# A change to a kernel

A Trainium2 kernel in raw Bass. Each change is traced through the code before it is run; then its result is given, and at the end why.

## The inputs

From the reference program:

~~~python
kernel_name = 'mk_dlrm_tower_d1_rec_r8_e086f3'
~~~

The reference program's inputs, by name, type and shape:

~~~text
dense_ctx: float32 [512, 16]
ids: int32 [512, 39]
tbl_0: float32 [125000, 16]
tbl_1: float32 [12500, 16]
tbl_2: float32 [12500, 16]
tbl_3: float32 [12500, 16]
tbl_4: float32 [1000, 16]
tbl_5: float32 [12500, 16]
tbl_6: float32 [1000, 16]
tbl_7: float32 [12500, 16]
tbl_8: float32 [125000, 16]
tbl_9: float32 [1250, 16]
tbl_10: float32 [1000, 16]
tbl_11: float32 [12500, 16]
tbl_12: float32 [1250, 16]
tbl_13: float32 [1250, 16]
tbl_14: float32 [1250, 16]
tbl_15: float32 [125000, 16]
tbl_16: float32 [1250, 16]
tbl_17: float32 [1250, 16]
tbl_18: float32 [1000, 16]
tbl_19: float32 [1250, 16]
tbl_20: float32 [1000, 16]
tbl_21: float32 [12500, 16]
tbl_22: float32 [12500, 16]
tbl_23: float32 [1250, 16]
tbl_24: float32 [1000, 16]
tbl_25: float32 [1250, 16]
tbl_26: float32 [12500, 16]
tbl_27: float32 [1000, 16]
tbl_28: float32 [1000, 16]
tbl_29: float32 [12500, 16]
tbl_30: float32 [12500, 16]
tbl_31: float32 [1250, 16]
tbl_32: float32 [12500, 16]
tbl_33: float32 [1000, 16]
tbl_34: float32 [12500, 16]
tbl_35: float32 [1000, 16]
tbl_36: float32 [12500, 16]
tbl_37: float32 [125000, 16]
tbl_38: float32 [1250, 16]
W_top1: float32 [400, 512]
b_top1: float32 [512]
W_top2: float32 [512, 256]
b_top2: float32 [256]
W_top3: float32 [256, 1]
L0_rec_f0: float32 [1521, 128]
L0_rec_f1: float32 [4992, 128]
L0_rec_f2: float32 [4992, 128]
~~~

## The kernel

This version passes the check below. Parts that the changes do not touch are left out, as marked.

~~~python
from contextlib import ExitStack
import numpy as np
import concourse.bass as bass
from concourse import mybir
BATCH, FIELDS, DIM, CROSS, CONTEXT = 512, 39, 16, 128, 16
HIDDEN1, HIDDEN2 = 512, 256
P = 128
GROUPS = P // FIELDS
GF = GROUPS * FIELDS
SPT = P // DIM
SPS = SPT * GROUPS
TILES = BATCH // SPT
STEPS = -(-TILES // GROUPS)
LAST_TILES = TILES - (STEPS - 1) * GROUPS
SHIFTS = (FIELDS + 1) // 2
PAIR_CHUNKS = -(-SHIFTS // GROUPS)
AGAIN = PAIR_CHUNKS * GROUPS - 1
FCOLS = FIELDS + 1
YF = 4
Y_CHUNKS = -(-FIELDS // YF)
Y_BANKS = 5
W1_BEGUN = 5
FIRST_CHUNKS = 3
FIRST_PARTS = [0, 3, 6, SPT]
FIRST_COLS = GROUPS * DIM
WARM_UP = 19
SHIFTED = (FIELDS + PAIR_CHUNKS - 1) * GROUPS
S_BUFS = (PAIR_CHUNKS + 1) * GROUPS * P // BATCH
W2_FIELDS = 3
MLP_LOADS = 12
# ... lines 31 to 33 left out
INIT_V, INIT_G, MULT_V, ADD_V, ADD_G = range(5)
KIND = [INIT_V, INIT_G, MULT_V, ADD_V, ADD_G, MULT_V, ADD_V, ADD_G, MULT_V, ADD_V]
SLOT = {c: i for i, c in enumerate(c for c in range(Y_CHUNKS) if KIND[c] in (ADD_V, ADD_G))}
def chunk_fields(c):
    return min(YF, FIELDS - c * YF)
PRODUCTS = sum(k != MULT_V for k in KIND)
PRODUCTS_TO = [sum(k != MULT_V for k in KIND[:c + 1]) for c in range(Y_CHUNKS)]
V_STEPS = [chunk_fields(c) if KIND[c] == MULT_V else 1 if KIND[c] == ADD_V else 0
           for c in range(Y_CHUNKS)]
V_OPS_TO = [sum(V_STEPS[:c + 1]) for c in range(Y_CHUNKS)]
V_OPS = V_OPS_TO[-1]
G_OPS_TO = [sum(k == ADD_G for k in KIND[:c + 1]) for c in range(Y_CHUNKS)]
G_OPS = G_OPS_TO[-1]
AT_ROWS = 2
AT_MULTIPLY = [2, 3, 5, 8, 11, 14, 17]
AT_SUM = [7, 10, 13, 16, 19, 22, 25]
AT_R0 = 29
AT_ROWS_FIRST = 16
AT_MULTIPLY_FIRST = [18, 20, 21, 22, 24, 25, 26]
AT_SUM_FIRST = [21, 22, 23, 25, 26, 27, 28]
AT_MULTIPLY_SECOND = [7, 9, 11, 13, 15, 17, 19]
AT_SUM_SECOND = [10, 13, 15, 17, 19, 21, 24]
FIRST_ADDS_AT = {5: 4, 8: 7}
AT_EXPAND = 2
TILE_ROWS_AT = {2: 1, 4: 2}
TILE_SPREAD_AT = {2: 1, 11: 2}
TILE_SPREAD_ON_AT = {3: 1, 12: 2}
TILE_PAIRS_AT = {3: 1, 12: 2}
TILE_PAIRS_ON_AT = {4: 1, 13: 2}
TILE_SUMS_AT = {6: 1, 15: 2}
TILE_SUMS_ON_AT = {7: 1, 17: 2}
def w1_piece(i):
    return slice(i * YF * CROSS, min((i + 1) * YF, FIELDS) * CROSS)
def multiplies_at(s):
    if isinstance(s, int) and s < 2:
        return AT_MULTIPLY_SECOND if s else AT_MULTIPLY_FIRST
    return AT_MULTIPLY
def rows_at(s):
    return AT_ROWS_FIRST if isinstance(s, int) and s == 0 else AT_ROWS
def is_first(s):
    return isinstance(s, int) and s == 0
def sums_at(s):
    if isinstance(s, int) and s < 2:
        return AT_SUM_SECOND if s else AT_SUM_FIRST
    return AT_SUM
PAIR_BUFS = 3
GATHERS_BEGUN = 4
TAKEN_FROM = 3
FIRST_DIAG = 3
GATHERS_AT = [(4, 5), (6,), (7,), (0,), (1, 2), (3,)]
FIRST_GATHERS_AT = [
    [[(1, tuple(range(SPT)))], [], [(2, (0, 1, 2, 3))], [(2, (4, 5))], [(2, (6, 7))], []],
    [[(3, (0, 1))], [(3, (2, 3))], [(3, (4, 5))], [(3, (6, 7))], [(4, (0, 1))], [(4, (2, 3))]],
]
AT_FOLD, AT_X2 = 2, 3
AT_S = 8
FIRST_S_AT = {25: 0, 28: 1}
R1_LATE = 2
H1_ON_POOL = 3
def program(nc, ids, offsets, table, identity, spread, w0_upper, w0_lower, w1, w2, dense, wt1,
            wt1_context, bt1, wt2, bt2, wt3, out):
    f32, f32r, i32 = mybir.dt.float32, mybir.dt.float32r, mybir.dt.int32
    ALU, ACT, AX = mybir.AluOpType, mybir.ActivationFunctionType, mybir.AxisListType
    ctx = ExitStack()
    with ctx:
        def sb(name, shape, dtype):
            return ctx.enter_context(nc.sbuf_tensor(name, shape, dtype))
        def ps(name):
            return ctx.enter_context(nc.psum_tensor(name, [P, 512], f32))
        def sem(name):
            return ctx.enter_context(nc.semaphore(name))
# ... lines 105 to 111 left out
        with ExitStack() as until_layer_2:
            w1_lo = until_layer_2.enter_context(
                nc.sbuf_tensor("w1_lo", [P, FIELDS * CROSS], f32r))
        with ExitStack() as until_w2_rounded:
            w2_raw = until_w2_rounded.enter_context(
                nc.sbuf_tensor("w2_raw", [P, FIELDS * CROSS], f32))
# ... lines 118 to 124 left out
        wt3_sb = sb("wt3_sb", [P, HIDDEN2 // P], f32)
        bt1_sb = sb("bt1_sb", [P, HIDDEN1 // P], f32)
        bt2_sb = sb("bt2_sb", [P, HIDDEN2 // P], f32)
# ... lines 128 to 131 left out
        x0_rows = sb("x0_rows", [P, 2, GROUPS, FCOLS], f32)
# ... lines 133 to 141 left out
        with ExitStack() as until_rounded:
            S = until_rounded.enter_context(nc.sbuf_tensor("S", [P, FCOLS, BATCH], f32))
# ... lines 144 to 155 left out
        with ExitStack() as early:
            def sb_early(name, shape, dtype):
                return early.enter_context(nc.sbuf_tensor(name, shape, dtype))
# ... lines 159 to 162 left out
        h2 = acc_v
# ... lines 164 to 170 left out
        LAYER_FIELDS = 2 * cols + 2
        y_sb = y_row[0:1, :]
        y_ps = [ps(f"y_ps{i}") for i in range(Y_BANKS)]
        rows_ps = ps("rows_ps")
        x1_ps = ps("x1_ps")
        s_ps = ps("s_ps")
        h_ps, h2_ps, r2_ps = [rows_ps, x1_ps, y_ps[1], y_ps[2]], y_ps[3:], y_ps[0]
        scratch = [nc.dram_tensor(f"x0_scratch{i}", [FIELDS + AGAIN, GROUPS * P], f32).ap()
                   for i in range(2)]
        first_ids_loaded, ids_loaded = sem("first_ids_loaded"), sem("ids_loaded")
        w0_loaded = sem("w0_loaded")
# ... lines 182 to 197 left out
        x0_loaded = sem("x0_loaded")
# ... lines 199 to 202 left out
        ones_set = sem("ones_set")
# ... lines 204 to 208 left out
        rows_copied = sem("rows_copied")
# ... lines 210 to 212 left out
        x1_lo_ready = sem("x1_lo_ready")
        r0_ready = sem("r0_ready")
# ... lines 215 to 228 left out
        h1_made, h2_made, y_made = sem("h1_made"), sem("h2_made"), sem("y_made")
# ... lines 230 to 232 left out
        h2_ready = [sem("h2_by_scalar"), sem("h2_by_vector")]
        y_ready, out_written = sem("y_ready"), sem("out_written")
        def loads_to(s):
            return s * 2 * 16 - 16
        def gathers_to(par, pair):
            return (pair + par) * SPT * 16
        def tile_parts(s):
            return s + GROUPS
        def writes_to(par, pair):
            return (pair + par) * 2 * 16
        def pair_rows(c):
            return GF
        def wait(engine, semaphore, value):
            if not isinstance(value, int) or value > 0:
                engine.wait_ge(semaphore, value)
        def y_bank(c):
            return y_ps[c % Y_BANKS]
        def rep_bank(t):
            return (y_ps[0] if t == 0 else s_ps)[0:GF, 0:P]
        def shifted_place(c):
            if c < FIRST_CHUNKS:
                return s_ps[0:GF, (c + 1) * P:(c + 2) * P]
            return rows_ps[0:GF, (c - FIRST_CHUNKS) * P:(c - FIRST_CHUNKS + 1) * P]
        def wait_chunk_used(engine, c, n):
            if KIND[c] == MULT_V:
                wait(engine, v_op, n * V_OPS + V_OPS_TO[c])
            else:
                wait(engine, prod_ready, n * PRODUCTS + PRODUCTS_TO[c])
        def tiles_of(s):
            return LAST_TILES if isinstance(s, int) and s == STEPS - 1 else GROUPS
        def has(s, ahead):
            return not isinstance(s, int) or s + ahead < STEPS
        def run_steps(engine, step, last_pairs=1):
            step(0, 0, 0)
            step(1, 1, 0)
            with engine.Fori(1, STEPS // 2 - last_pairs) as k:
                step(k * 2, 0, k)
                step(k * 2 + 1, 1, k)
            for s in range(STEPS - 2 * last_pairs, STEPS):
                step(s, s % 2, s // 2)
        block = ctx.enter_context(nc.Block())
        @block.sync
        def _(sp):
# ... lines 276 to 287 left out
            def load_later():
                for dst, src in ((wt1_sb[:, :, :], wt1), (wt2_sb[:, :, :], wt2),
                                 (wt3_sb[:, :], wt3), (bt1_sb[:, :], bt1), (bt2_sb[:, :], bt2),
                                 (w2_whole[:, :], w2[:, 0:W2_WHOLE * CROSS])):
                    sp.dma_start(dst, src).then_inc(mlp_loaded, 16)
                for i in range(3):
                    rows = slice(i * CONTEXT, (i + 1) * CONTEXT)
                    sp.dma_start(wt1_context_raw[rows, :], wt1_context).then_inc(mlp_loaded, 16)
                    sp.dma_start(dense_raw[rows, :], dense).then_inc(mlp_loaded, 16)
            def to_scratch(s, par, pair):
                sp.wait_ge(gather_done[par], gathers_to(par, pair))
                sp.sem_inc(sp_waits_over, 1)
                if not isinstance(s, int) or s > 2:
                    sp.wait_ge(x0_loaded, loads_to(s - 2))
                for w, fields in enumerate((FIELDS, AGAIN)):
                    written = bass.AP(tensor=scratch[par].tensor, offset=w * FIELDS * GROUPS * P,
                                      ap=[[GROUPS * P, fields], [P, GROUPS], [1, P]])
                    sp.dma_start(written, gathered[0:fields * GROUPS, par, :]).then_inc(
                        scratch_written[par], 16)
# ... lines 307 to 323 left out
            def to_scratch_and_back(s, par, pair):
                to_scratch(s, par, pair)
                back(s, par, pair)
            def diag(s, par, pair, samples=range(SPT)):
                sp.wait_ge(rows_copied, tile_parts(s))
                sp.sem_inc(sp_waits_over, 1)
                wait(sp, s_made, (s - 1) * GROUPS)
                sp.sem_inc(sp_waits_over, 1)
                for b in samples:
                    rows = slice(b * DIM, (b + 1) * DIM)
                    sp.dma_start(x0_diag[rows, par, :, b * FCOLS:(b + 1) * FCOLS],
                                 x0_rows[rows, par, :, :]).then_inc(diag_loaded[par], 16)
            sp.wait_ge(diag_cleared, 1)
            to_scratch(1, 1, 0)
# ... lines 338 to 341 left out
            to_scratch_and_back(2, 0, 1)
            diag(2, 0, 1)
            to_scratch_and_back(3, 1, 1)
            load_later()
            with sp.Fori(2, STEPS // 2) as k:
                diag(k * 2 - 1, 1, k - 1)
                to_scratch_and_back(k * 2, 0, k)
# ... lines 349 to 353 left out
            for i in range(len(W2_LOADS) - 1):
                cols = slice(W2_LOADS[i] * W2_FIELDS * CROSS, W2_LOADS[i + 1] * W2_FIELDS * CROSS)
                sp.dma_start(w2_raw[:, cols], w2[:, cols]).then_inc(w2_loaded[i], 16)
            sp.wait_ge(y_ready, 1)
            sp.dma_start(out, y_sb[:, :]).then_inc(out_written, 16)
            sp.wait_ge(out_written, 16)
        @block.gpsimd
        def _(gp):
            def take_rows(s, par, pair):
                wait(gp, gather_done[par], gathers_to(par, pair - 1))
                gp.sem_inc(waits_over, 1)
                nc.gpsimd.tensor_copy(
                    rows_now[:, par, :],
                    rows_sb[:, bass.ds(s * SPT, SPT)]).then_inc(rows_taken, 1)
# ... lines 368 to 381 left out
            def add(s, par, t, c):
                n, tp = s * GROUPS + t, (par * GROUPS + t) % 2
                width = chunk_fields(c) * CROSS
                gp.wait_ge(prod_ready, n * PRODUCTS + PRODUCTS_TO[c])
                wait(gp, g_op, n * G_OPS + G_OPS_TO[c] - 1)
                nc.gpsimd.tensor_tensor(acc_g[:, tp, 0:width], acc_g[:, tp, 0:width],
                                        prod[:, SLOT[c], 0:width], ALU.add).then_inc(g_op, 1)
# ... lines 389 to 431 left out
        def _(act):
            def copy_rows(s, par, pair):
                tiles = tiles_of(s)
                act.wait_ge(transposed, s)
                wait(act, v_op, (s - 1) * GROUPS * V_OPS)
                wait(act, diag_loaded[par], pair * SPT * 16)
                nc.scalar.activation(
                    x0_rows[:, par, 0:tiles, 0:FIELDS],
                    rows_ps[:, 0:GF].rearrange("p (f t) -> p t f", t=GROUPS)[:, 0:tiles, :],
                    ACT.Copy).then_inc(rows_copied, 1)
            def round_x1(s, par):
                width = tiles_of(s) * P
                act.wait_ge(pairs_used, s * PAIR_CHUNKS)
                nc.scalar.activation(x1_hi[:, par, 0:width], x1_ps[:, 0:width],
                                     ACT.Copy).then_inc(x1_hi_ready, 1)
            def copy_rep(t):
                act.wait_ge(x0_spread, t * 3 + (1 if t == 0 else 2))
                wait(act, first_pairs, t * 2)
                nc.scalar.activation(first_rep, rep_bank(t), ACT.Copy).then_inc(rep_ready, 1)
            def copy_tile_rows(t):
                act.wait_ge(transposed_first, t + 1)
                nc.scalar.activation(x0_rows[:, 0, t, 0:FIELDS],
                                     x1_ps[:, GROUPS * P:GROUPS * P + FIELDS],
                                     ACT.Copy).then_inc(rows_copied, 1)
            def round_tile(t):
                act.wait_ge(first_summed, t + 1)
                cols = slice(t * P, (t + 1) * P)
                nc.scalar.activation(x1_hi[:, 0, cols], x1_ps[:, cols],
                                     ACT.Copy).then_inc(x1_hi_ready, 1)
            def copy_s(s, t):
                n = s * GROUPS + t
                act.wait_ge(s_made, n + 1)
                nc.scalar.activation(
                    S[:, :, bass.ds(s * SPS + t * SPT, SPT)],
                    s_ps[:, 0:SPT * FCOLS].rearrange("p (b f) -> p f b", f=FCOLS),
                    ACT.Copy).then_inc(s_copied, 1)
            def multiply(s, par, t, c):
                n, tp = s * GROUPS + t, (par * GROUPS + t) % 2
# ... lines 470 to 486 left out
            def step(s, par, pair):
                if not is_first(s):
                    act.wait_ge(rows_copied, tile_parts(s))
                for t in range(tiles_of(s)):
                    if is_first(s):
                        act.wait_ge(rows_copied, t + 1)
                    for c in range(Y_CHUNKS):
                        at = t * Y_CHUNKS + c
                        if KIND[c] != MULT_V:
                            multiply(s, par, t, c)
                        if is_first(s):
                            if at + W1_BEGUN < Y_CHUNKS:
                                round_w1(at + W1_BEGUN)
                            if at in TILE_ROWS_AT:
                                copy_tile_rows(TILE_ROWS_AT[at])
                            if at in TILE_SPREAD_AT:
                                copy_rep(TILE_SPREAD_AT[at])
                            if at in TILE_SUMS_ON_AT:
                                round_tile(TILE_SUMS_ON_AT[at])
                        if has(s, 1):
# ... lines 507 to 519 left out
            def round_w1(i):
                cols = w1_piece(i)
                act.wait_ge(w1_loaded[i], 16)
                nc.scalar.activation(w1_hi[:, cols], w1_raw[:, cols],
                                     ACT.Copy).then_inc(w1_hi_ready, 1)
            copy_rep(0)
            act.wait_ge(ones_set, 1)
            copy_tile_rows(0)
            round_w1(0)
            round_w1(1)
            round_tile(0)
            for i in range(2, W1_BEGUN):
                round_w1(i)
            run_steps(act, step)
            def round_w2(i):
                cols = slice(i * W2_FIELDS * CROSS, (i + 1) * W2_FIELDS * CROSS)
                if i in W2_LOADS:
                    act.wait_ge(w2_loaded[W2_LOADS.index(i)], 16)
                nc.scalar.activation(w2_hi[:, cols], w2_raw[:, cols],
                                     ACT.Copy).then_inc(w2_hi_ready, 1)
            act.wait_ge(mlp_loaded, MLP_LOADS * 16)
            nc.scalar.activation(wt1_context_parts[:, :], wt1_context_raw[:, :],
                                 ACT.Copy).then_inc(context_rounded, 1)
            nc.scalar.activation(dense_parts[:, :], dense_raw[:, :],
                                 ACT.Copy).then_inc(context_rounded, 1)
# ... lines 545 to 556 left out
            act.wait_ge(mlp_loaded, MLP_LOADS * 16)
            act.wait_ge(s_used, LAYER_FIELDS)
            nc.scalar.activation(wt2_hi, wt2_sb[:, :, :], ACT.Copy).then_inc(wt_hi_ready, 1)
            nc.scalar.activation(wt1_hi, wt1_sb[:, 2, :], ACT.Copy).then_inc(wt_hi_ready, 1)
            act.wait_ge(r2_made, 1)
            nc.scalar.activation(r2_hi, r2_ps[:, :], ACT.Copy).then_inc(r2_hi_ready, 1)
            for m in range(HIDDEN1 // P):
                act.wait_ge(h1_made, m + 1)
                nc.scalar.activation(h1_hi[:, m, :], h_ps[m][:, :], ACT.Relu,
                                     bias=bt1_sb[:, m:m + 1]).then_inc(h1_hi_ready, 1)
            act.wait_ge(h2_made, 1)
            nc.scalar.activation(h2[:, 0, :], h2_ps[0][:, :], ACT.Relu,
                                 bias=bt2_sb[:, 0:1]).then_inc(h2_ready[0], 1)
        @block.vector
        def _(dve):
            def multiply_pairs(s, par, c):
                width, rows, buf = tiles_of(s) * P, pair_rows(c), c % PAIR_BUFS
                begin = c * GROUPS * P
                shifted = x0_shifted[0:rows, begin:begin + width]
                if isinstance(s, int) and s == 1 and c < FIRST_CHUNKS:
                    dve.wait_ge(x0_first_loaded, 2 * 16)
                else:
                    dve.wait_ge(x0_loaded, loads_to(s))
                if c >= PAIR_BUFS:
                    dve.wait_ge(pairs_used, (s - 1) * PAIR_CHUNKS + c - PAIR_BUFS + 1)
                elif isinstance(s, int) and s == 1:
                    dve.wait_ge(first_summed, GROUPS)
                else:
                    dve.wait_ge(pairs_used, (s - 2) * PAIR_CHUNKS + max(
                        i for i in range(PAIR_CHUNKS) if i % PAIR_BUFS == c) + 1)
                nc.vector.tensor_tensor(pairs[0:rows, buf, 0:width], x0_rep[0:rows, 0:width],
                                        shifted, ALU.mult).then_inc(pairs_ready, 1)
            def expand_tile(t):
                begin, end = FIRST_PARTS[t], FIRST_PARTS[t + 1]
                dve.wait_ge(first_done[t], (end - begin) * 16)
                shape = [GF, end - begin, GROUPS, DIM]
                into = by_tile[:, begin * FIRST_COLS:end * FIRST_COLS]
                rows = first_gathered[:, begin * DIM:end * DIM]
                nc.vector.tensor_tensor(
                    into.rearrange("p (g j d) -> p g j d", g=end - begin, j=GROUPS),
                    rows.rearrange("p (g d) -> p g d", d=DIM).unsqueeze(2).to_broadcast(shape),
                    group_mask.unsqueeze(1).unsqueeze(3).to_broadcast(shape),
                    ALU.mult).then_inc(by_tile_ready, 1)
            def multiply_tile(t, begin, end):
                dve.wait_ge(rep_ready, t + 1)
                dve.wait_ge(x0_spread, t * 3 + (2 if begin == 0 else 3))
                wait(dve, first_summed, t)
                bank = s_ps[0:GF, P:4 * P] if begin == 0 else rows_ps[0:GF, :]
                count = end - begin
                nc.vector.tensor_tensor(
                    pairs_flat[:, begin * P:end * P].rearrange("p (c w) -> p c w", w=P),
                    bank.rearrange("p (c w) -> p c w", w=P),
                    first_rep.unsqueeze(1).to_broadcast([GF, count, P]),
                    ALU.mult).then_inc(first_pairs, 1)
            def rest_of_tile(t):
                cols = slice(t * P, (t + 1) * P)
                dve.wait_ge(x1_hi_ready, t + 1)
                nc.vector.tensor_tensor(x1_lo[:, 0, cols], x1_ps[:, cols], x1_hi[:, 0, cols],
                                        ALU.subtract).then_inc(x1_lo_ready, 1)
            def sum_tile(t):
                nc.vector.tensor_reduce(
                    r0[:, t * SPT:(t + 1) * SPT],
                    x1_ps[:, t * P:(t + 1) * P].rearrange("p (b d) -> p b d", d=DIM),
                    axis=AX.X, op=ALU.add).then_inc(r0_ready, 1)
            def rest_of_x1(s, par):
                width = tiles_of(s) * P
                dve.wait_ge(x1_hi_ready, tile_parts(s))
                nc.vector.tensor_tensor(x1_lo[:, par, 0:width], x1_ps[:, 0:width],
                                        x1_hi[:, par, 0:width], ALU.subtract).then_inc(x1_lo_ready, 1)
            def sum_x1(s, par):
                tiles = tiles_of(s)
                nc.vector.tensor_reduce(
                    r0[:, bass.ds(s * SPS, tiles * SPT)],
                    x1_ps[:, 0:tiles * P].rearrange("p (b d) -> p b d", d=DIM),
                    axis=AX.X, op=ALU.add).then_inc(r0_ready, 1)
            def steps_on(lane, c):
                before = max((i for i in range(c) if V_STEPS[i]), default=None)
                if before is None:
                    return 0
                done = lane + 1 if KIND[before] == MULT_V else 1
                return V_OPS_TO[before] - V_STEPS[before] + done
# ... lines 638 to 655 left out
            def add_product(c):
                width = chunk_fields(c) * CROSS
                dve.wait_ge(prod_ready, PRODUCTS_TO[c])
                wait(dve, g_op, G_OPS_TO[c] - 1)
                nc.vector.tensor_tensor(acc_g[:, 0, 0:width], acc_g[:, 0, 0:width],
                                        prod[:, SLOT[c], 0:width], ALU.add).then_inc(g_op, 1)
            def merge(n, tp):
                dve.wait_ge(v_op, (n + 1) * V_OPS)
                dve.wait_ge(g_op, (n + 1) * G_OPS)
                nc.vector.tensor_tensor(acc_v[:, tp, :], acc_v[:, tp, :], acc_g[:, tp, :],
                                        ALU.add).then_inc(folded, 1)
            def fold(n, tp):
                dve.wait_ge(folded, n * 2 + 1)
                nc.vector.tensor_tensor(acc_v[:, tp, 0:2 * CROSS], acc_v[:, tp, 0:2 * CROSS],
                                        acc_v[:, tp, 2 * CROSS:4 * CROSS], ALU.add).then_inc(folded, 1)
            def make_x2(n, tp):
                dve.wait_ge(folded, n * 2 + 2)
                wait(dve, s_made, n - 1)
                nc.vector.tensor_tensor(x2[:, tp, :], acc_v[:, tp, 0:CROSS],
                                        acc_v[:, tp, CROSS:2 * CROSS], ALU.add).then_inc(x2_ready, 1)
            def rest_of_w1(i):
                cols = w1_piece(i)
                dve.wait_ge(w1_hi_ready, i + 1)
                nc.vector.tensor_tensor(w1_lo[:, cols], w1_raw[:, cols], w1_hi[:, cols],
                                        ALU.subtract).then_inc(w1_lo_ready, 1)
            def step(s, par, pair):
                if not is_first(s):
                    dve.wait_ge(rows_copied, tile_parts(s))
                for t in range(tiles_of(s)):
                    if is_first(s):
                        dve.wait_ge(rows_copied, t + 1)
                    for c in range(Y_CHUNKS):
# ... lines 688 to 690 left out
                        if is_first(s):
# ... lines 692 to 696 left out
                                multiply_tile(TILE_PAIRS_AT[at], 0, FIRST_CHUNKS)
                            if at in TILE_PAIRS_ON_AT:
                                multiply_tile(TILE_PAIRS_ON_AT[at], FIRST_CHUNKS, PAIR_CHUNKS)
                            if at in FIRST_ADDS_AT:
                                add_product(FIRST_ADDS_AT[at])
                            if at in TILE_SUMS_ON_AT:
                                rest_of_tile(TILE_SUMS_ON_AT[at])
                                sum_tile(TILE_SUMS_ON_AT[at])
                        n, before = s * GROUPS + t, (par * GROUPS + t + 1) % 2
                        if c == AT_FOLD and (t or not isinstance(s, int) or s):
                            fold(n - 1, before)
                        if c == AT_X2 and (t or not isinstance(s, int) or s):
                            make_x2(n - 1, before)
                        if has(s, 1):
                            if at in multiplies_at(s):
                                multiply_pairs(s + 1, 1 - par, multiplies_at(s).index(at))
                            if at == sums_at(s)[-1]:
                                rest_of_x1(s + 1, 1 - par)
                            if at == AT_R0:
                                sum_x1(s + 1, 1 - par)
                    merge(n, (par * GROUPS + t) % 2)
            nc.vector.memset(x0_rows[:, :, :, FIELDS:FCOLS], 1.0).then_inc(ones_set, 1)
            nc.vector.memset(x0_diag[:, :, :, :], 0.0).then_inc(diag_cleared, 1)
            dve.wait_ge(spread_loaded, 16)
            expand_tile(0)
            dve.wait_ge(w0_loaded, 32)
            nc.vector.tensor_tensor(w0[:, :], w0_raw[0], w0_raw[1], ALU.add).then_inc(w0_ready, 1)
            multiply_tile(0, 0, FIRST_CHUNKS)
            multiply_tile(0, FIRST_CHUNKS, PAIR_CHUNKS)
            rest_of_w1(0)
            rest_of_tile(0)
            rest_of_w1(1)
            sum_tile(0)
            rest_of_w1(2)
            expand_tile(1)
            for i in range(3, W1_BEGUN):
                rest_of_w1(i)
            run_steps(dve, step)
            fold(TILES - 1, (TILES - 1) % 2)
            make_x2(TILES - 1, (TILES - 1) % 2)
# ... lines 737 to 741 left out
            def rest_of_w2(i):
                cols = slice(i * W2_FIELDS * CROSS, (i + 1) * W2_FIELDS * CROSS)
                dve.wait_ge(w2_hi_ready, i - W2_LOADS[0] + 1)
                nc.vector.tensor_tensor(w2_lo[:, cols], w2_raw[:, cols], w2_hi[:, cols],
                                        ALU.subtract).then_inc(w2_lo_ready, 1)
# ... lines 747 to 765 left out
            for m in range(HIDDEN1 // P):
                dve.wait_ge(h1_hi_ready, m + 1)
                nc.vector.tensor_scalar(h1[:, m, :], h_ps[m][:, :], bt1_sb[:, m:m + 1], 0.0,
                                        ALU.add, ALU.max).then_inc(h1_whole, 1)
            dve.wait_ge(h1_whole, HIDDEN1 // P)
            for m in range(H1_ON_POOL, HIDDEN1 // P):
                nc.vector.tensor_tensor(h1_lo[:, m, :], h1[:, m, :], h1_hi[:, m, :],
                                        ALU.subtract).then_inc(h1_lo_ready[1], 1)
            dve.wait_ge(h2_made, 2)
            nc.vector.tensor_scalar(h2[:, 1, :], h2_ps[1][:, :], bt2_sb[:, 1:2], 0.0,
                                    ALU.add, ALU.max).then_inc(h2_ready[1], 1)
            dve.wait_ge(y_made, 1)
            nc.vector.tensor_copy(y_sb[:, :], s_ps[0:1, :]).then_inc(y_ready, 1)
        @block.tensor
        def _(pe):
            mm = nc.tensor.matmul
            def transpose_rows(s, par, pair):
                pe.wait_ge(gather_done[par], gathers_to(par, pair))
                if isinstance(s, int) and s == 1:
                    pe.wait_ge(first_pairs, GROUPS * 2)
                else:
                    pe.wait_ge(rows_copied, tile_parts(s - 1))
                nc.tensor.transpose(rows_ps[:, 0:GF], gathered[:, par, :],
                                    identity_sb[:, :]).then_inc(transposed, 1)
            def sum_pairs(s, par, c):
                width, rows, i = tiles_of(s) * P, pair_rows(c), (s - 1) * PAIR_CHUNKS + c
                if c == 0:
                    pe.wait_ge(r0_ready, tile_parts(s - 1))
                out, buf = x1_ps[:, 0:width], c % PAIR_BUFS
                w = slice(c * CROSS, (c + 1) * CROSS)
                first, final = c == 0, c == PAIR_CHUNKS - 1
                pe.wait_ge(pairs_ready, i + 1)
                mm(out, w0[0:rows, w], pairs[0:rows, buf, 0:width], start=first,
                   stop=final).then_inc(pairs_used, 1)
            def y_chunk(s, par, t, c):
                n, width = s * GROUPS + t, chunk_fields(c) * CROSS
                if c >= Y_BANKS:
                    wait_chunk_used(pe, c - Y_BANKS, n)
                elif not isinstance(n, int) or n > 0:
                    wait_chunk_used(pe, c + Y_CHUNKS - Y_BANKS, n - 1)
                if isinstance(s, int) and s == 0 and t == 0:
                    pe.wait_ge(w1_lo_ready, c + 1)
                y = y_bank(c)[:, 0:width]
                w = slice(c * YF * CROSS, c * YF * CROSS + width)
                hi, lo = x1_hi[:, par, t * P:(t + 1) * P], x1_lo[:, par, t * P:(t + 1) * P]
                mm(y, hi, w1_hi[:, w], start=True, stop=False)
                mm(y, hi, w1_lo[:, w], start=False, stop=False)
                mm(y, lo, w1_hi[:, w], start=False, stop=True).then_inc(
                    y_for_vector if KIND[c] == MULT_V else y_for_scalar, 1)
            def make_s(s, par, pair, t):
                n, tp = s * GROUPS + t, (par * GROUPS + t) % 2
                pe.wait_ge(x2_ready, n + 1)
                pe.wait_ge(diag_loaded[par], (pair + 1) * SPT * 16)
                wait(pe, s_copied, n)
                if isinstance(n, int) and n == 0:
                    pe.wait_ge(first_pairs, GROUPS * 2 - 1)
                mm(s_ps[:, 0:SPT * FCOLS], x2[:, tp, :], x0_diag[:, par, t, :],
                   start=True, stop=True).then_inc(s_made, 1)
            def step(s, par, pair):
                if not is_first(s):
                    pe.wait_ge(x1_hi_ready, tile_parts(s))
                    pe.wait_ge(x1_lo_ready, tile_parts(s))
                for t in range(tiles_of(s)):
                    if is_first(s):
                        pe.wait_ge(x1_hi_ready, t + 1)
                        pe.wait_ge(x1_lo_ready, t + 1)
                    for c in range(Y_CHUNKS):
                        at = t * Y_CHUNKS + c
                        y_chunk(s, par, t, c)
# ... lines 835 to 846 left out
                        if has(s, 1):
                            if at == rows_at(s):
                                transpose_rows(s + 1, 1 - par, pair + par)
                            if at in sums_at(s):
                                sum_pairs(s + 1, 1 - par, sums_at(s).index(at))
                        if is_first(s):
                            if at in FIRST_S_AT:
                                make_s(s, par, pair, FIRST_S_AT[at])
                        elif c == AT_S:
                            if t > 0:
                                make_s(s, par, pair, t - 1)
                            elif not isinstance(s, int) or s > 0:
                                make_s(s - 1, 1 - par, pair - 1 + par, GROUPS - 1)
            def tile_cols(t):
                return by_tile[:, t * P:(t + 1) * P]
            def tile_rows(t):
                pe.wait_ge(by_tile_ready, t + 1)
                wait(pe, rows_copied, t)
                if t > 0:
                    pe.wait_ge(r0_ready, 1)
                mm(x1_ps[:, GROUPS * P:GROUPS * P + FIELDS], tile_cols(t),
                   repeated_to[:, 0:GF:GROUPS], start=True, stop=True).then_inc(transposed_first, 1)
            def repeat_tile(t):
                if t > 0:
                    pe.wait_ge(first_pairs, t * 2 - 1)
                mm(rep_bank(t), repeated_to, tile_cols(t), start=True,
                   stop=True).then_inc(x0_spread, 1)
            def shift_tile(t, begin, end):
                wait(pe, first_pairs, t * 2 - 1 if begin == 0 else t * 2)
                for c in range(begin, end):
                    last = mm(shifted_place(c), shifted_to[:, c * GROUPS:c * GROUPS + GF],
                              tile_cols(t), start=True, stop=True)
                last.then_inc(x0_spread, 1)
            def sum_tile_pairs(t, begin, end):
                if t == 0:
                    pe.wait_ge(rows_copied, 1)
                else:
                    pe.wait_ge(rows_copied, GROUPS)
                    pe.wait_ge(r0_ready, t)
                pe.wait_ge(first_pairs, t * 2 + (1 if begin == 0 else 2))
                for c in range(begin, end):
                    last = mm(x1_ps[:, t * P:(t + 1) * P], w0[:, c * CROSS:(c + 1) * CROSS],
                              pairs_flat[:, c * P:(c + 1) * P], start=c == 0,
                              stop=c == PAIR_CHUNKS - 1)
                if end == PAIR_CHUNKS:
                    last.then_inc(first_summed, 1)
            pe.wait_ge(identity_loaded, 16)
            for _ in range(WARM_UP):
                mm(y_ps[4][0:GF, 0:GF], identity_sb[:, :], identity_sb[:, :], start=True, stop=True)
            pe.wait_ge(spread_loaded, 16)
            pe.wait_ge(by_tile_ready, 1)
            repeat_tile(0)
            shift_tile(0, 0, FIRST_CHUNKS)
            tile_rows(0)
            shift_tile(0, FIRST_CHUNKS, PAIR_CHUNKS)
            pe.wait_ge(w0_ready, 1)
            sum_tile_pairs(0, 0, FIRST_CHUNKS)
            sum_tile_pairs(0, FIRST_CHUNKS, PAIR_CHUNKS)
            run_steps(pe, step)
            def units_of(m):
                return slice(m * P, (m + 1) * P)
            def hidden_from_r0(m):
                mm(h_ps[m][:, :], wt1_sb[:, 0, units_of(m)], r0[:, :], start=True, stop=False)
            def hidden_from_r1(m):
                mm(h_ps[m][:, :], wt1_sb[:, 1, units_of(m)], S[:, FIELDS, :], start=False, stop=False)
            pe.wait_ge(mlp_loaded, MLP_LOADS * 16)
            pe.wait_ge(r0_ready, tile_parts(STEPS - 1))
            pe.wait_ge(rows_copied, tile_parts(STEPS - 1))
            hidden_from_r0(0)
            hidden_from_r0(1)
# ... lines 917 to 943 left out
            def hidden_from_r2(m, rest):
                if rest:
                    mm(h_ps[m][:, :], wt1_hi[:, units_of(m)], r2_lo, start=False,
                       stop=True).then_inc(h1_made, 1)
                else:
                    mm(h_ps[m][:, :], wt1_hi[:, units_of(m)], r2_hi, start=False, stop=False)
                    mm(h_ps[m][:, :], wt1_lo[:, units_of(m)], r2_hi, start=False, stop=False)
# ... lines 951 to 967 left out
            for m in range(HIDDEN2 // P):
                for k in range(HIDDEN1 // P):
                    if k < H1_ON_POOL:
                        pe.wait_ge(h1_lo_ready[0], k + 1)
                    else:
                        pe.wait_ge(h1_lo_ready[1], k - H1_ON_POOL + 1)
                    last = mm(h2_ps[m][:, :], wt2_hi[:, k, units_of(m)], h1_lo[:, k, :],
                              start=False, stop=k == HIDDEN1 // P - 1)
                last.then_inc(h2_made, 1)
            for m in range(HIDDEN2 // P):
                pe.wait_ge(h2_ready[m], 1)
                last = mm(s_ps[0:1, :], wt3_sb[:, m:m + 1], h2[:, m, :],
                          start=m == 0, stop=m == HIDDEN2 // P - 1)
            last.then_inc(y_made, 1)
def pair_layout(w0):
    w0 = w0.reshape(FIELDS, FIELDS, CROSS)
    upper = np.zeros((FIELDS, GROUPS, PAIR_CHUNKS, CROSS), np.float32)
    lower = np.zeros((FIELDS, GROUPS, PAIR_CHUNKS, CROSS), np.float32)
    f = np.arange(FIELDS)
    for s in range(SHIFTS):
        j, c = s // PAIR_CHUNKS, s % PAIR_CHUNKS
        upper[:, j, c] = w0[f, (f + s) % FIELDS]
        if s:
            lower[:, j, c] = w0[(f + s) % FIELDS, f]
    return upper.reshape(GF, -1), lower.reshape(GF, -1)
def kernel(**inputs):
# ... lines 994 to 1007 left out
    at = np.arange(SHIFTED)
# ... lines 1009 to 1011 left out
    def by_g(w):
        return w.reshape(FIELDS, CROSS, CROSS).transpose(1, 0, 2)
# ... lines 1014 to 1034 left out
    args = [nc.dram_tensor(k, v.shape, mybir.dt.from_np(v.dtype), kind="ExternalInput").ap()
            for k, v in arrays.items()]
    out = nc.dram_tensor("out_y", (1, BATCH), mybir.dt.float32, kind="ExternalOutput").ap()
# ... lines 1038 to 1041 left out
~~~

## The check

Each version is built for the chip and then run in the instruction-level simulator with its race detector on. The run must end, and the outputs must be finite and agree with the reference within bounds. A version can fail by a data race, a semaphore race, a deadlock, NaN or inf, wrong values, a read of memory that it has not written, or a refusal by the build. The simulator fills memory that was never written with NaN and refuses most reads of bytes that still belong to an earlier tile. The race detector takes semaphore waits and drains, with what follows from them, as order. Queue order serves between TensorE's matmuls and transposes, except in the row-tile case below; on another engine it does not order a compute instruction's write after an earlier compute instruction's read, whatever the distance. It also counts as data races, when nothing orders them, two engines on one PSUM bank and 32-partition quadrant, reads included; two matmuls from different row tiles of one tiling mode into one bank and quadrant; and two Pool instructions in which different Q7 cores both read or both write the same 16 partitions, the cores being counted from each operand's start partition. A wait on an engine's compute instruction covers its earlier compute instructions. Most reads of SBUF or PSUM bytes last written under another tensor's name are refused, padding included.

## Change 1, to the kernel above

~~~diff
--- before.py
+++ after.py
@@ -49,19 +49,22 @@
 AT_SUM = [7, 10, 13, 16, 19, 22, 25]
 AT_R0 = 29
 AT_ROWS_FIRST = 16
-AT_MULTIPLY_FIRST = [18, 20, 21, 22, 24, 25, 26]
-AT_SUM_FIRST = [21, 22, 23, 25, 26, 27, 28]
+AT_MULTIPLY_FIRST = [22, 23, 24, 24, 25, 26, 27]
+AT_SUM_FIRST = [24, 25, 26, 27, 28, 28, 29]
 AT_MULTIPLY_SECOND = [7, 9, 11, 13, 15, 17, 19]
 AT_SUM_SECOND = [10, 13, 15, 17, 19, 21, 24]
 FIRST_ADDS_AT = {5: 4, 8: 7}
-AT_EXPAND = 2
-TILE_ROWS_AT = {2: 1, 4: 2}
-TILE_SPREAD_AT = {2: 1, 11: 2}
-TILE_SPREAD_ON_AT = {3: 1, 12: 2}
-TILE_PAIRS_AT = {3: 1, 12: 2}
-TILE_PAIRS_ON_AT = {4: 1, 13: 2}
-TILE_SUMS_AT = {6: 1, 15: 2}
-TILE_SUMS_ON_AT = {7: 1, 17: 2}
+AT_EXPAND = 4
+TILE_ROWS_AT = {4: 1, 12: 2}
+TILE_SPREAD_AT = {4: 1, 11: 2}
+TILE_SPREAD_ON_AT = {5: 1, 12: 2}
+TILE_COPIES_AT = {2: 1, 11: 2}
+TILE_ROWS_COPIED_AT = {2: 1, 12: 2}
+TILE_PAIRS_AT = {2: 1, 12: 2}
+TILE_PAIRS_ON_AT = {3: 1, 13: 2}
+TILE_SUMS_AT = {7: 1, 15: 2}
+TILE_SUMS_ON_AT = {8: 1, 17: 2}
+TILE_RESTS_AT = {5: 1, 17: 2}
 def w1_piece(i):
     return slice(i * YF * CROSS, min((i + 1) * YF, FIELDS) * CROSS)
 def multiplies_at(s):
@@ -83,13 +86,14 @@
 GATHERS_AT = [(4, 5), (6,), (7,), (0,), (1, 2), (3,)]
 FIRST_GATHERS_AT = [
     [[(1, tuple(range(SPT)))], [], [(2, (0, 1, 2, 3))], [(2, (4, 5))], [(2, (6, 7))], []],
-    [[(3, (0, 1))], [(3, (2, 3))], [(3, (4, 5))], [(3, (6, 7))], [(4, (0, 1))], [(4, (2, 3))]],
+    [[(3, (0, 1, 2))], [(3, (3, 4))], [(3, (5, 6, 7))], [], [(4, (0, 1))], [(4, (2, 3))]],
 ]
 AT_FOLD, AT_X2 = 2, 3
 AT_S = 8
-FIRST_S_AT = {25: 0, 28: 1}
+FIRST_S_AT = {26: 0, 29: 1}
 R1_LATE = 2
-H1_ON_POOL = 3
+HALVES = [slice(0, BATCH // 2), slice(BATCH // 2, BATCH)]
+H1_ON_POOL = 2
 def program(nc, ids, offsets, table, identity, spread, w0_upper, w0_lower, w1, w2, dense, wt1,
             wt1_context, bt1, wt2, bt2, wt3, out):
     f32, f32r, i32 = mybir.dt.float32, mybir.dt.float32r, mybir.dt.int32
@@ -175,6 +179,7 @@
         x1_ps = ps("x1_ps")
         s_ps = ps("s_ps")
         h_ps, h2_ps, r2_ps = [rows_ps, x1_ps, y_ps[1], y_ps[2]], y_ps[3:], y_ps[0]
+        out_ps = [s_ps[0:1, 0:BATCH // 2], rows_ps[0:1, 0:BATCH // 2]]
         scratch = [nc.dram_tensor(f"x0_scratch{i}", [FIELDS + AGAIN, GROUPS * P], f32).ap()
                    for i in range(2)]
         first_ids_loaded, ids_loaded = sem("first_ids_loaded"), sem("ids_loaded")
@@ -249,6 +254,10 @@
             return y_ps[c % Y_BANKS]
         def rep_bank(t):
             return (y_ps[0] if t == 0 else s_ps)[0:GF, 0:P]
+        def rows_place(t):
+            if t == 0:
+                return y_ps[Y_BANKS - 1][:, 0:FIELDS]
+            return x1_ps[:, GROUPS * P:GROUPS * P + FIELDS]
         def shifted_place(c):
             if c < FIRST_CHUNKS:
                 return s_ps[0:GF, (c + 1) * P:(c + 2) * P]
@@ -342,6 +351,7 @@
             to_scratch_and_back(2, 0, 1)
             diag(2, 0, 1)
             to_scratch_and_back(3, 1, 1)
+            sp.wait_ge(x0_loaded, loads_to(3))
             load_later()
             with sp.Fori(2, STEPS // 2) as k:
                 diag(k * 2 - 1, 1, k - 1)
@@ -354,7 +364,7 @@
             for i in range(len(W2_LOADS) - 1):
                 cols = slice(W2_LOADS[i] * W2_FIELDS * CROSS, W2_LOADS[i + 1] * W2_FIELDS * CROSS)
                 sp.dma_start(w2_raw[:, cols], w2[:, cols]).then_inc(w2_loaded[i], 16)
-            sp.wait_ge(y_ready, 1)
+            sp.wait_ge(y_ready, 2)
             sp.dma_start(out, y_sb[:, :]).then_inc(out_written, 16)
             sp.wait_ge(out_written, 16)
         @block.gpsimd
@@ -450,8 +460,7 @@
                 nc.scalar.activation(first_rep, rep_bank(t), ACT.Copy).then_inc(rep_ready, 1)
             def copy_tile_rows(t):
                 act.wait_ge(transposed_first, t + 1)
-                nc.scalar.activation(x0_rows[:, 0, t, 0:FIELDS],
-                                     x1_ps[:, GROUPS * P:GROUPS * P + FIELDS],
+                nc.scalar.activation(x0_rows[:, 0, t, 0:FIELDS], rows_place(t),
                                      ACT.Copy).then_inc(rows_copied, 1)
             def round_tile(t):
                 act.wait_ge(first_summed, t + 1)
@@ -497,10 +506,10 @@
                         if is_first(s):
                             if at + W1_BEGUN < Y_CHUNKS:
                                 round_w1(at + W1_BEGUN)
-                            if at in TILE_ROWS_AT:
-                                copy_tile_rows(TILE_ROWS_AT[at])
-                            if at in TILE_SPREAD_AT:
-                                copy_rep(TILE_SPREAD_AT[at])
+                            if at in TILE_ROWS_COPIED_AT:
+                                copy_tile_rows(TILE_ROWS_COPIED_AT[at])
+                            if at in TILE_COPIES_AT:
+                                copy_rep(TILE_COPIES_AT[at])
                             if at in TILE_SUMS_ON_AT:
                                 round_tile(TILE_SUMS_ON_AT[at])
                         if has(s, 1):
@@ -523,11 +532,11 @@
                 nc.scalar.activation(w1_hi[:, cols], w1_raw[:, cols],
                                      ACT.Copy).then_inc(w1_hi_ready, 1)
             copy_rep(0)
-            act.wait_ge(ones_set, 1)
-            copy_tile_rows(0)
             round_w1(0)
             round_w1(1)
             round_tile(0)
+            act.wait_ge(ones_set, 1)
+            copy_tile_rows(0)
             for i in range(2, W1_BEGUN):
                 round_w1(i)
             run_steps(act, step)
@@ -567,6 +576,8 @@
             act.wait_ge(h2_made, 1)
             nc.scalar.activation(h2[:, 0, :], h2_ps[0][:, :], ACT.Relu,
                                  bias=bt2_sb[:, 0:1]).then_inc(h2_ready[0], 1)
+            act.wait_ge(y_made, 1)
+            nc.scalar.activation(y_sb[:, HALVES[0]], out_ps[0], ACT.Copy).then_inc(y_ready, 1)
         @block.vector
         def _(dve):
             def multiply_pairs(s, par, c):
@@ -697,11 +708,11 @@
                                 multiply_tile(TILE_PAIRS_AT[at], 0, FIRST_CHUNKS)
                             if at in TILE_PAIRS_ON_AT:
                                 multiply_tile(TILE_PAIRS_ON_AT[at], FIRST_CHUNKS, PAIR_CHUNKS)
+                            if at in TILE_RESTS_AT:
+                                rest_of_tile(TILE_RESTS_AT[at])
+                                sum_tile(TILE_RESTS_AT[at])
                             if at in FIRST_ADDS_AT:
                                 add_product(FIRST_ADDS_AT[at])
-                            if at in TILE_SUMS_ON_AT:
-                                rest_of_tile(TILE_SUMS_ON_AT[at])
-                                sum_tile(TILE_SUMS_ON_AT[at])
                         n, before = s * GROUPS + t, (par * GROUPS + t + 1) % 2
                         if c == AT_FOLD and (t or not isinstance(s, int) or s):
                             fold(n - 1, before)
@@ -727,10 +738,9 @@
             rest_of_tile(0)
             rest_of_w1(1)
             sum_tile(0)
-            rest_of_w1(2)
+            for i in range(2, W1_BEGUN):
+                rest_of_w1(i)
             expand_tile(1)
-            for i in range(3, W1_BEGUN):
-                rest_of_w1(i)
             run_steps(dve, step)
             fold(TILES - 1, (TILES - 1) % 2)
             make_x2(TILES - 1, (TILES - 1) % 2)
@@ -772,10 +782,11 @@
                 nc.vector.tensor_tensor(h1_lo[:, m, :], h1[:, m, :], h1_hi[:, m, :],
                                         ALU.subtract).then_inc(h1_lo_ready[1], 1)
             dve.wait_ge(h2_made, 2)
-            nc.vector.tensor_scalar(h2[:, 1, :], h2_ps[1][:, :], bt2_sb[:, 1:2], 0.0,
-                                    ALU.add, ALU.max).then_inc(h2_ready[1], 1)
-            dve.wait_ge(y_made, 1)
-            nc.vector.tensor_copy(y_sb[:, :], s_ps[0:1, :]).then_inc(y_ready, 1)
+            for half in HALVES:
+                nc.vector.tensor_scalar(h2[:, 1, half], h2_ps[1][:, half], bt2_sb[:, 1:2], 0.0,
+                                        ALU.add, ALU.max).then_inc(h2_ready[1], 1)
+            dve.wait_ge(y_made, 2)
+            nc.vector.tensor_copy(y_sb[:, HALVES[1]], out_ps[1]).then_inc(y_ready, 1)
         @block.tensor
         def _(pe):
             mm = nc.tensor.matmul
@@ -805,11 +816,15 @@
                     wait_chunk_used(pe, c + Y_CHUNKS - Y_BANKS, n - 1)
                 if isinstance(s, int) and s == 0 and t == 0:
                     pe.wait_ge(w1_lo_ready, c + 1)
+                    if c == Y_BANKS - 1:
+                        pe.wait_ge(rows_copied, 1)
                 y = y_bank(c)[:, 0:width]
                 w = slice(c * YF * CROSS, c * YF * CROSS + width)
                 hi, lo = x1_hi[:, par, t * P:(t + 1) * P], x1_lo[:, par, t * P:(t + 1) * P]
                 mm(y, hi, w1_hi[:, w], start=True, stop=False)
                 mm(y, hi, w1_lo[:, w], start=False, stop=False)
+                if is_first(s) and c == 0:
+                    pe.wait_ge(x1_lo_ready, t + 1)
                 mm(y, lo, w1_hi[:, w], start=False, stop=True).then_inc(
                     y_for_vector if KIND[c] == MULT_V else y_for_scalar, 1)
             def make_s(s, par, pair, t):
@@ -828,7 +843,6 @@
                 for t in range(tiles_of(s)):
                     if is_first(s):
                         pe.wait_ge(x1_hi_ready, t + 1)
-                        pe.wait_ge(x1_lo_ready, t + 1)
                     for c in range(Y_CHUNKS):
                         at = t * Y_CHUNKS + c
                         y_chunk(s, par, t, c)
@@ -862,9 +876,8 @@
             def tile_rows(t):
                 pe.wait_ge(by_tile_ready, t + 1)
                 wait(pe, rows_copied, t)
-                if t > 0:
-                    pe.wait_ge(r0_ready, 1)
-                mm(x1_ps[:, GROUPS * P:GROUPS * P + FIELDS], tile_cols(t),
+                wait(pe, r0_ready, t)
+                mm(rows_place(t), tile_cols(t),
                    repeated_to[:, 0:GF:GROUPS], start=True, stop=True).then_inc(transposed_first, 1)
             def repeat_tile(t):
                 if t > 0:
@@ -878,10 +891,8 @@
                               tile_cols(t), start=True, stop=True)
                 last.then_inc(x0_spread, 1)
             def sum_tile_pairs(t, begin, end):
-                if t == 0:
-                    pe.wait_ge(rows_copied, 1)
-                else:
-                    pe.wait_ge(rows_copied, GROUPS)
+                if t > 0:
+                    pe.wait_ge(rows_copied, t + 1)
                     pe.wait_ge(r0_ready, t)
                 pe.wait_ge(first_pairs, t * 2 + (1 if begin == 0 else 2))
                 for c in range(begin, end):
@@ -897,11 +908,11 @@
             pe.wait_ge(by_tile_ready, 1)
             repeat_tile(0)
             shift_tile(0, 0, FIRST_CHUNKS)
-            tile_rows(0)
             shift_tile(0, FIRST_CHUNKS, PAIR_CHUNKS)
             pe.wait_ge(w0_ready, 1)
             sum_tile_pairs(0, 0, FIRST_CHUNKS)
             sum_tile_pairs(0, FIRST_CHUNKS, PAIR_CHUNKS)
+            tile_rows(0)
             run_steps(pe, step)
             def units_of(m):
                 return slice(m * P, (m + 1) * P)
@@ -974,11 +985,12 @@
                     last = mm(h2_ps[m][:, :], wt2_hi[:, k, units_of(m)], h1_lo[:, k, :],
                               start=False, stop=k == HIDDEN1 // P - 1)
                 last.then_inc(h2_made, 1)
-            for m in range(HIDDEN2 // P):
-                pe.wait_ge(h2_ready[m], 1)
-                last = mm(s_ps[0:1, :], wt3_sb[:, m:m + 1], h2[:, m, :],
-                          start=m == 0, stop=m == HIDDEN2 // P - 1)
-            last.then_inc(y_made, 1)
+            pe.wait_ge(h2_ready[0], 1)
+            for half, y in zip(HALVES, out_ps):
+                mm(y, wt3_sb[:, 0:1], h2[:, 0, half], start=True, stop=False)
+            for i, (half, y) in enumerate(zip(HALVES, out_ps)):
+                pe.wait_ge(h2_ready[1], i + 1)
+                mm(y, wt3_sb[:, 1:2], h2[:, 1, half], start=False, stop=True).then_inc(y_made, 1)
 def pair_layout(w0):
     w0 = w0.reshape(FIELDS, FIELDS, CROSS)
     upper = np.zeros((FIELDS, GROUPS, PAIR_CHUNKS, CROSS), np.float32)
~~~

### Trace

1. Inventory of the diff.
 - Constants: new AT_MULTIPLY_FIRST, AT_SUM_FIRST, AT_EXPAND and tile schedules, with separate tables for ACT copies and DVE rests.
 - FIRST_GATHERS_AT regrouped, FIRST_S_AT {26:0, 29:1}, HALVES, H1_ON_POOL = 2.
 - `out_ps` in s_ps and rows_ps; `rows_place`, with tile 0 in y_ps[4].
 - SP: a wait on x0_loaded before `load_later`, and y_ready 2.
 - ACT: `copy_tile_rows(0)` moved after `round_tile(0)`; a half output copy.
 - DVE: rest/sum of tiles at TILE_RESTS_AT, `expand_tile(1)` later, h2 and y in halves.
 - PE: x1_lo_ready wait inside `y_chunk`, rows_copied wait at bank 4, `tile_rows(0)` last in the prologue, new waits in `sum_tile_pairs`, final matmuls in halves.
 - Sizes: GROUPS = 3, GF = 117, STEPS = 22, PAIR_CHUNKS = 7, Y_CHUNKS = 10. Step 0 has at = 0..29.

2. Tile 0 rows in y_ps[4]. PE writes [128, 39] there after the warm-up matmuls, on the same engine. ACT reads after `transposed_first` 1. The first y chunk in that bank waits: `if c == Y_BANKS - 1: pe.wait_ge(rows_copied, 1)`. The ACT copy needs ones_set from DVE's first memset and a matmul that precedes the PE step. Bank 4 has no unordered pair here.

3. Can `sum_tile_pairs(0)` drop its rows_copied wait? The rows no longer lie in x1_ps, and the pairs are covered by first_pairs 1 and 2. `tile_rows(1)` writes x1_ps after r0_ready 1. That DVE sum follows `rest_of_tile(0)`, which waited x1_hi_ready 1, so both readers are finished.

4. Tile 1 across engines. PE reaches y chunk 4 with w1_lo_ready 5 (five `rest_of_w1` calls before DVE's steps) and rows_copied 1. ACT at 2 then waits transposed_first 2 and x0_spread 5, both given by PE at 4. DVE at 2 waits rep_ready 2, and at 3 it waits x0_spread 6, given at PE 5. Chunk 5 on PE needs prod_ready 1 from ACT at 0. This chain advances. The PE lines that call these helpers and DVE's expand call are left out; the named constants are taken as their positions.

5. Does `repeat_tile(2)` at PE 11 read by_tile before it is written? `tile_rows(2)`, which waits by_tile_ready 3, comes only at 12. But chunk 10 waited x1_lo_ready 2, incremented by `rest_of_tile(1)` at DVE 5, after the expansion at 4. The wait on that instruction covers the earlier one. For tile 1 the wait is in `tile_rows(1)`, at the same position as its spread; their order within the position is left out, and both tables pair them as before.

6. DVE at 5 waits x1_hi_ready 2. ACT gives it at 8 after first_summed 2, which PE gives at 8. PE chunk 7 needs v_op 4 (DVE at 2), chunk 8 needs prod_ready 3; neither needs DVE beyond 4. PE chunk 10 needs v_op 9, from DVE 5. No cycle. Tile 2: PE 11/12, ACT 11/12, DVE 12/13, PE 15/17, ACT and DVE 17; r0_ready 2 guards x1_ps. Consistent.

7. The moved x1_lo wait: only the third matmul reads `lo`, and the wait stands before it at c = 0. Later chunks follow it on PE. Closed.

8. SP waits x0_loaded for loads_to(3) = 80. `back(3)` has already been issued, and DVE's `multiply_pairs` for step 3 needs the same count. Later loads are issued by SP itself after this wait. `back` is partly left out; the count agrees with DVE's.

9. The step 1 pair schedule. DVE runs `if at in multiplies_at(s): multiply_pairs(s + 1, 1 - par, multiplies_at(s).index(at))`. The new list is [22, 23, 24, 24, 25, 26, 27]. What does the duplicate 24 do? One `if` per at makes one call, and `.index(24)` returns 2.
 - at 22: c 0; 23: c 1; 24: c 2; 25: c 4; 26: c 5; 27: c 6.
 - c 3 is never multiplied. pairs_ready rises by 6 instead of 7 in this step.

10. PE uses `sums_at(s).index(at)` in the same form on [24, 25, 26, 27, 28, 28, 29].
 - at 24: c 0; 25: c 1; 26: c 2; 27: c 3; 28: c 4; 29: c 6.
 - c 5 is never summed. pairs_used could reach only 6.

11. Waits by hand. `sum_pairs` has i = c for s = 1 and waits pairs_ready c + 1.
 - DVE c 0, 1, 2 wait first_summed 3, reached at PE 17. pairs_ready = 3.
 - PE c 0, 1, 2 wait 1, 2, 3; pairs_used = 3.
 - DVE c 4 waits pairs_used 2, making pairs_ready 4; c 5 waits 3, making 5.
 - PE c 3 waits 4: met. It reads buffer 0, still c 0's products, finite but wrong. pairs_used = 4.
 - DVE c 6 waits pairs_used 4, overwrites buffer 0 afterwards, pairs_ready = 6. That order is enforced, so no race arises from the skip.
 - PE c 4 waits 5: met, pairs_used = 5.
 - PE c 6 at 29 waits pairs_ready 7. The count is 6.

12. Could a seventh increment come from later? The next is DVE's `multiply_pairs(2, ...)` in step 1. Before that, at 29, DVE runs `rest_of_x1(1)`, which waits x1_hi_ready 4. That comes from ACT's `round_x1`, which waits pairs_used 7, with 5 present. `multiply_pairs` is the only printed source of pairs_ready. PE, ACT and DVE therefore wait on each other for ever, on every schedule.

13. `make_s` at 26 waits x2_ready 1 and diag_loaded; DVE made x2 at at = 13. The one at 29 stands after the stuck sum in PE's step. Neither releases the wait.

14. The tail: halves [0,256) and [256,512) use separate banks s_ps and rows_ps; h2_ready[1] counts 1 and 2 and y_ready counts to 2 from two engines, with SP waiting for 2. The tail is not reached.

15. Weighing. The tile reordering closes on counted waits. The duplicated entries drop one multiply and one sum. Wrong values would follow if the run continued, but the wait for pairs_ready 7 stops it first, within step 0. The forecast is a deadlock, certain from printed lines.

Verdict before the run: it deadlocks (chance of passing: 2 in 100).

### Result

The version deadlocked.

~~~text
DeadlockException: Deadlock detected!
simulate(): machine quiescent with 13 timeline(s) still parked — deadlock:
  Core 0: ACT waits for PE, PE waits for DVE, DVE waits for ACT.
  The program has branches, so an instruction said to be still to come may never run.
  Core 0: ACT is stuck at I-998 (Activation, kernel.py:455): pairs_used (Sem149) is 5 and must be >= 7. PE I-3551 (Matmult, kernel.py:809) would add 1, but PE is stuck at it; 28 more instructions would add to it.
  Core 0: PE is stuck at I-3551 (Matmult, kernel.py:809): pairs_ready (Sem148) is 6 and must be >= 7. DVE I-2212 (TensorTensor, kernel.py:598) would add 1, but comes 22 instructions after I-2177, where DVE is stuck; 27 more instructions would add to it.
  Core 0: DVE is stuck at I-2177 (TensorTensor, kernel.py:635): x1_hi_ready (Sem150) is 3 and must be >= 4. ACT I-998 (Activation, kernel.py:455) would add 1, but ACT is stuck at it; 4 more instructions would add to it.
  Core 0: SP is stuck at I-111 (DMACopy, kernel.py:323): pairs_ready (Sem148) is 6 
~~~

## Trying a fix

Steps 9 to 12 found it: the duplicates 24 and 28 leave `pairs_ready` 6 where PE needs 7, `pairs_used` 5 where ACT needs 7, and `x1_hi_ready` 3 where DVE needs 4. Both lists need seven distinct positions; starting earlier keeps their ends at 27 and 29.

~~~diff
--- before.py
+++ after.py
@@ -50,6 +50,6 @@
 AT_R0 = 29
 AT_ROWS_FIRST = 16
-AT_MULTIPLY_FIRST = [22, 23, 24, 24, 25, 26, 27]
-AT_SUM_FIRST = [24, 25, 26, 27, 28, 28, 29]
+AT_MULTIPLY_FIRST = [21, 22, 23, 24, 25, 26, 27]
+AT_SUM_FIRST = [23, 24, 25, 26, 27, 28, 29]
 AT_MULTIPLY_SECOND = [7, 9, 11, 13, 15, 17, 19]
 AT_SUM_SECOND = [10, 13, 15, 17, 19, 21, 24]
~~~

Each multiply stands two positions before its sum, and the multiply that reuses a buffer stands one position after the sum that frees it. Both counters gain 7, so `round_x1` and `rest_of_x1` proceed. Positions 21 and 23 follow the last tile sum at 17. The remaining risk is a fault hidden behind the deadlock, in left-out helper calls, Pool code or the halved tail; the printed waits there close, so passing is likely. Chance of passing: 86 in 100.

The patched version passed the check.

The pass confirms that seven distinct positions per list end the deadlock, with the rest of the change in place; the patched version was not run on a chip. The patch cures the fault and adds no wait. It gives up the doubled positions, and in step 0 the first three products and the first five sums move one position earlier, so that they begin at 21 and 23. Both loops still look up with `.index(at)`, so a repeated entry would drop a call again.

## Why change 1 failed

The rule comes from the code: the counted waits require all seven `multiply_pairs` and all seven `sum_pairs` calls, while `if at in …` with `.index(at)` makes one call per position. Before the change each list held seven distinct positions, which protected these lines. A chip would be harmed too (not run). The Trainium skill's page on debugging hangs names unsatisfiable semaphore waits as a cause of hangs.

The trace in hindsight. The forecast was right, by the real cause. Steps 9 to 12 decided it, and their counts hold against the message.

Steps 4 to 6 took the tile helpers and the expansion at their named constants, because the calling lines are partly left out. Step 8 relied on the count of `back`, also partly left out. The failing run got past the tile schedule to the first pair sums, and the patched version passes with the tile schedules, the SP wait and the halved tail unchanged. That settles those doubts for the simulator.

The stale read of buffer 0 at chunk 3, noted in step 11, has the same cause and is gone in the patched version, where chunk 3 is multiplied at 24 and summed at 26.

To carry over. When a schedule table looked up with `at in list` and `list.index(at)` is edited, check that its entries stay distinct. If one repeats, count the calls made against the semaphore values that the waits require.
